# A change to a kernel

A Trainium2 kernel in raw Bass. Each change is traced through the code before it is run; then its result is given, and at the end why.

## The inputs

The reference program's inputs, by name, type and shape:

~~~text
L0_attn_a_x: float32 [4, 512, 128]
L0_attn_a_w_attn: float32 [128, 384]
L0_attn_a_w_proj: float32 [128, 128]
L0_attn_a_decay_raw: float32 [16]
L0_attn_b_xw: float32 [128]
L0_attn_b_rW: float32 [128, 128]
L0_attn_b_kW: float32 [128, 128]
L0_attn_b_vW: float32 [128, 128]
L0_attn_b_gW: float32 [128, 128]
L0_attn_b_r_la: float32 [64, 128]
L0_attn_b_r_lb: float32 [128, 64]
L0_attn_b_r_ll: float32 [128]
L0_attn_b_k_la: float32 [64, 128]
L0_attn_b_k_lb: float32 [128, 64]
L0_attn_b_k_ll: float32 [128]
L0_attn_b_v_la: float32 [64, 128]
L0_attn_b_v_lb: float32 [128, 64]
L0_attn_b_v_ll: float32 [128]
L0_attn_b_g_la: float32 [64, 128]
L0_attn_b_g_lb: float32 [128, 64]
L0_attn_b_g_ll: float32 [128]
L0_attn_b_d_la: float32 [64, 128]
L0_attn_b_d_lb: float32 [128, 64]
L0_attn_b_d_ll: float32 [128]
L0_attn_b_ln_w: float32 [8]
L0_attn_b_ln_b: float32 [8]
L0_attn_b_oW: float32 [128, 128]
L0_attn_b_init_state: float32 [16, 8, 8]
L0_attn_b_u: float32 [128]
L0_ffn_ln_g: float32 [128]
L0_ffn_ln_b: float32 [128]
L0_ffn_Wr: float32 [128, 7]
L0_ffn_W1: float32 [7, 128, 512]
L0_ffn_W3: float32 [7, 128, 512]
L0_ffn_W2: float32 [7, 512, 128]
L0_ffn_W1s: float32 [128, 512]
L0_ffn_W3s: float32 [128, 512]
L0_ffn_W2s: float32 [512, 128]
L1_attn_a_Wq: float32 [128, 1024]
L1_attn_a_Wkv: float32 [128, 128]
L1_attn_a_Wo: float32 [1024, 128]
L1_attn_b_w_qkv: float32 [128, 512]
L1_attn_b_b_qkv: float32 [512]
L1_attn_b_w_g: float32 [128, 256]
L1_attn_b_b_g: float32 [256]
L1_attn_b_w_p: float32 [256, 128]
L1_attn_b_b_p: float32 [128]
L1_ffn_gate_w: float32 [8, 128]
L1_ffn_w_gate: float32 [8, 128, 176]
L1_ffn_w_up: float32 [8, 128, 176]
L1_ffn_w_down: float32 [8, 176, 128]
L1_ffn_sw_gate: float32 [128, 176]
L1_ffn_sw_up: float32 [128, 176]
L1_ffn_sw_down: float32 [176, 128]
L1_ffn_shared_gate_w: float32 [1, 128]
~~~

## The kernel

This version passes the check below. Parts that the changes do not touch are left out, as marked.

~~~python
from contextlib import ExitStack
import concourse.bass as bass
from concourse import mybir
F32 = mybir.dt.float32
BF16 = mybir.dt.bfloat16
U32 = mybir.dt.uint32
ALU = mybir.AluOpType
ACT = mybir.ActivationFunctionType
AX = mybir.AxisListType
P = 128
B, T = 4, 512
TPB = T // P
NT = B * TPB
# ... lines 14 to 17 left out
A_HEADS, A_HD = 16, 8
W_HEADS, W_HD, LORA = 16, 8, 64
# ... lines 20 to 22 left out
M_HEADS, M_HD = 16, 64
# ... lines 24 to 31 left out
    def sb(self, name, shape, dt=F32):
        return self.ctx.enter_context(self.nc.sbuf_tensor(name, shape, dt, allow_name_mangling=True))
# ... lines 34 to 37 left out
        self.sem = ctx.enter_context(nc.semaphore(name))
        self.lead = self.base = lead
    def at(self, n):
        return self.base + n
    def passed(self, n):
        self.base += n
# ... lines 44 to 68 left out
def norm_transpose(nc, S, X, xnT, ident, twice=False, gain=None, shift=None, xn=None, logits=None, Wr=None, load=None, pad=None, came=None, here=None, feed=None):
    scale, offset = (1.0 + EPS, EPS * EPS) if twice else (1.0, EPS)
    with ExitStack() as ctx:
        room = Room(nc, ctx)
# ... lines 73 to 88 left out
        def _(dve):
# ... lines 90 to 108 left out
            for step in range(B + 1):
                b, done = step, step - 1
# ... lines 111 to 244 left out
        self.nc, self.X, self.Y, self.W, self.ident = nc, X, Y, W, ident
# ... lines 246 to 277 left out
def split3(own, nc, value, rest, hi, mid, lo):
    own.link(nc.vector.tensor_copy(hi, value))
    own.link(nc.vector.tensor_tensor(rest, value, hi, ALU.subtract))
    own.link(nc.vector.tensor_copy(mid, rest))
    return nc.vector.tensor_tensor(lo, rest, mid, ALU.subtract)
def routed_experts(nc, S, X, xnT, py, gateT, sel, Wg, Wu, Wd, E, FT, ident, C, loaded, loaded_at, store):
    EX = E + 1
    with ExitStack() as ctx:
        room = Room(nc, ctx)
# ... lines 287 to 298 left out
        have, expd, parted, gates_turned, gates_ready, opened, multiplied, spread = (
# ... lines 300 to 359 left out
        def _(act):
# ... lines 361 to 365 left out
            for f in range(FT):
# ... lines 367 to 372 left out
                if f == 5:
                    act.wait_ge(expd.sem, expd.at(1))
                    nc.scalar.activation(ex[:, :], ex[:, :], ACT.Exp)
                    nc.scalar.activation(sh[:, :], sh[:, :], ACT.Exp, scale=-1.0).then_inc(expd.sem, 1)
# ... lines 377 to 391 left out
        def _(dve):
# ... lines 393 to 415 left out
            nc.vector.tensor_tensor(ex[:, :], v2[:, :], v1[:, :], ALU.subtract).then_inc(expd.sem, 1)
            dve.wait_ge(expd.sem, expd.at(2))
# ... lines 418 to 425 left out
            split3(own, nc, comb[:, :, 0:EX], rest[:, :, 0:EX], *pv).then_inc(parted.sem, 1)
# ... lines 427 to 455 left out
def capacity_block(nc, S, X, xn, xnT, lp, Wg, Wu, Wd, gb, rows_in, outbox, ident, C, shared_here, all_here, clear_outbox, outbox_zeroed, back):
    E, FT, CAP = FF0_EXPERTS, FF0_DIM // P, FF0_CAPACITY
    TILES, PAIRS_ = 3 * FF0_EXPERTS, 2 * NT
# ... lines 459 to 465 left out
    with ExitStack() as ctx:
        room = Room(nc, ctx)
# ... lines 468 to 471 left out
        kept, place, gates, off = (room.sb(n, [P, PAIRS_]) for n in ("kept", "place", "gates", "off"))
        steps, tile_of = room.sb("steps", [P, PAIRS_, TILES + 1]), room.sb("tile_of", [P, PAIRS_, TILES])
        told, slot_of = room.sb("told", [P, PAIRS_, 2 * TILES]), room.sb("slot_of", [P, PAIRS_, P])
        second, first, missing = (room.sb(n, [P, TILES]) for n in ("second", "first", "missing"))
# ... lines 476 to 486 left out
        have, expd, chosen, counted, spread, inverted, known, targets = (
# ... lines 488 to 498 left out
        def _(sp):
            rows = rows_in.rearrange("(p n) d -> p n d", n=NT)
            for b in range(B):
                sp.dma_start(rows[:, b * TPB:(b + 1) * TPB, :], xn[:, b * TPB:(b + 1) * TPB, :]).then_inc(put_in.sem, 16)
            clear_outbox(sp)
            for half in range(2):
                sp.wait_ge(stored[half].sem, stored[half].at(PUT * puts(half)))
            rows = outbox.rearrange("(k p n) d -> p k n d", k=2, p=P)
            for b in range(B):
                sp.dma_start(back[:, :, b * TPB:(b + 1) * TPB, :], rows[:, :, b * TPB:(b + 1) * TPB, :]).then_inc(returned[b].sem, 16)
# ... lines 509 to 542 left out
        def _(pe):
# ... lines 544 to 552 left out
            def up(j, f):
                kind, i = jobs[j]
# ... lines 555 to 564 left out
                nc.tensor.matmul(pu[:, u % 2, 0:width[kind]], Wu[:, at:at + P], x, start=True, stop=True).then_inc(proj.sem, 1)
            def down_products(j):
                kind, i = jobs[j]
# ... lines 568 to 580 left out
            def count():
# ... lines 582 to 584 left out
                nc.tensor.matmul(tp[:, PAIRS_ * 8:2 * PAIRS_ * 8], C["ones"][:, :], flat, start=True, stop=True).then_inc(counted.sem, 1)
# ... lines 586 to 617 left out
        def _(act):
# ... lines 619 to 622 left out
            for j, (kind, i) in enumerate(jobs):
                if kind == "expert" and i == 0:
                    enter(j)
                for f in range(FT):
# ... lines 627 to 635 left out
                    if j == 0 and f == 3:
                        act.wait_ge(expd.sem, expd.at(1))
                        nc.scalar.activation(ex[:, :], ex[:, :], ACT.Exp).then_inc(expd.sem, 1)
# ... lines 639 to 641 left out
        def _(dve):
# ... lines 643 to 646 left out
            def take(j):
                kind, i = jobs[j]
# ... lines 649 to 677 left out
            nc.vector.tensor_tensor(ex[:, :], v2[:, :], v1[:, :], ALU.subtract).then_inc(expd.sem, 1)
# ... lines 679 to 700 left out
            dve.wait_ge(expd.sem, expd.at(2))
# ... lines 702 to 744 left out
    for half in range(2):
        stored[half].passed(PUT * puts(half))
def retention_project(nc, S, xnT, W, qT, kT, VG, here):
    with ExitStack() as ctx:
        room = Room(nc, ctx)
        t1, t2 = room.sb("t1", [P, T]), room.sb("t2", [P, T])
        qk = room.ps("qk", [P, 4, T])
        vg = room.ps("vg", [P, 4, 2, 256])
        qk_ready, rotated, vg_ready, vg_copied = (S[k] for k in ("qk_ready", "rotated", "vg_ready", "vg_copied"))
# ... lines 754 to 758 left out
        def _(pe):
            for b in range(B):
# ... lines 761 to 765 left out
                ins.then_inc(qk_ready.sem, 1)
                for t in range(TPB):
                    n = b * TPB + t
                    if n >= 4:
                        pe.wait_ge(vg_copied.sem, vg_copied.at(n - 3))
# ... lines 771 to 773 left out
                    ins.then_inc(vg_ready.sem, 1)
        @block.vector
        def _(dve):
            own = Steps(dve, S["dve"])
            for b in range(B):
                dve.wait_ge(qk_ready.sem, qk_ready.at(b + 1))
# ... lines 780 to 786 left out
                for n in range(b * TPB, (b + 1) * TPB):
                    dve.wait_ge(vg_ready.sem, vg_ready.at(n + 1))
                    nc.vector.tensor_tensor(VG[:, n, :, :], vg[:, n % 4, :, :], W["bvg"][:, :, :], ALU.add).then_inc(vg_copied.sem, 1)
# ... lines 790 to 794 left out
def retention_heads(nc, S, X, W, qT, kT, VG, ident):
# ... lines 796 to 798 left out
    PAIRS_ = TPB // 2
    with ExitStack() as ctx:
        room = Room(nc, ctx)
# ... lines 802 to 826 left out
        def _(pe):
# ... lines 828 to 842 left out
            def scores(g):
# ... lines 844 to 848 left out
                for c in range(2):
                    n = 2 * c2 + c
                    for i in range(2):
                        rows = slice(64 * f + 32 * i, 64 * f + 32 * (i + 1))
# ... lines 853 to 855 left out
            def cross(b, f):
# ... lines 857 to 864 left out
                ins.then_inc(crossed.sem, 1)
# ... lines 866 to 985 left out
        def _(pool):
            def decay_queries(b):
                if b >= 2:
                    pool.wait_ge(crossed.sem, crossed.at(2 * (b - 1)))
# ... lines 990 to 1008 left out
        def _(dve):
            own = Steps(dve, S["dve"])
            def scale_keys(b):
# ... lines 1012 to 1014 left out
                nc.vector.tensor_tensor(kd[:, :, :], kb[:, 0:(TPB - 1) * P].rearrange("p (m c) -> p m c", m=TPB - 1),
                                        W["kdec"][:, :].unsqueeze(1).broadcast_to([P, TPB - 1, P]), ALU.mult).then_inc(kscaled.sem, 1)
            def mask(b, first):
                dve.wait_ge(kv_ready.sem, kv_ready.at(2 * b + (1 if first else 2)))
                m = slice(0, 2) if first else slice(2, 3)
                k = 2 if first else 1
                if first and b >= 2:
                    dve.wait_ge(crossed.sem, crossed.at(2 * (b - 1)))
# ... lines 1023 to 1099 left out
def retention(nc, S, X, C, D, ident, feed):
    with ExitStack() as ctx:
        room = Room(nc, ctx)
# ... lines 1103 to 1109 left out
        big, made = S["big"], S["made"]
        small = S["small"]
        first = (("wqk", "re_wqk"), ("bqk", "re_bqk"), ("wv", "re_wv"), ("wg", "re_wg"), ("xq_cos", "xq_cos"), ("xq_sin", "xq_sin"),
# ... lines 1113 to 1115 left out
        def load(sp):
            for n, key in first:
                sp.dma_start(W[n][:, :] if len(W[n].shape) == 2 else W[n][:, :, :], D[key]).then_inc(big.sem, 16)
            for i, key in enumerate(("re_bv", "re_bg")):
                sp.dma_start(W["bvg"][:, i, :], D[key].broadcast_to([P, 256])).then_inc(big.sem, 16)
            for n, key in then:
                sp.dma_start(W[n][:, :] if len(W[n].shape) == 2 else W[n][:, :, :], D[key]).then_inc(small.sem, 16)
            sp.wait_ge(big.sem, big.at(16 * (len(first) + 2)))
        def pad(pool):
            nc.gpsimd.memset(W["one"][0:1, :], 1.0).then_inc(made.sem, 1)
            pool.wait_ge(made.sem, made.at(1))
        with ExitStack() as inner:
            xnT = Room(nc, inner).sb("xnT", [P, B * T])
# ... lines 1129 to 1131 left out
            retention_project(nc, S, xnT, W, qT, kT, VG, (small.sem, small.at(16 * len(then))))
            small.passed(16 * len(then))
        retention_heads(nc, S, X, W, qT, kT, VG, ident)
def recurrent(nc, S, X, C, D, ident, feed):
    DEC, V_, K, R, G_ = range(5)
    XW, U = 5, 6
    PAIRS_ = W_HD // 2
    SLOTS = B * PAIRS_
    with ExitStack() as ctx:
        room = Room(nc, ctx)
        xnT = room.sb("xnT", [P, B * T])
# ... lines 1143 to 1155 left out
        norm_transpose(nc, S, X, xnT, ident, load=load, feed=feed)
        dx, lerp = room.sb("dx", [P, B, T]), room.sb("lerp", [P, B, T])
        th, part = room.sb("th", [P, 2, T]), room.sb("part", [P, 5, T])
# ... lines 1159 to 1165 left out
        ph, pl, px, py = room.ps("ph", [P, 2, T]), room.ps("pl", [P, 2, T]), room.ps("px", [P, 3, T]), room.ps("py", [P, T])
# ... lines 1167 to 1173 left out
        with nc.Block() as block:
            @block.sync
            def _(sp):
                for b in range(B):
# ... lines 1178 to 1185 left out
                    for j in range(W_HD):
                        row = vd[b].rearrange("(h j) t -> h j t", j=W_HD)[:, j, :]
                        sp.dma_start(vb[:, b % 2, j, :], row.unsqueeze(1).broadcast_to([W_HEADS, W_HD, T])).then_inc(arrived[j // 2].sem, 16)
            @block.tensor
            def _(pe):
# ... lines 1191 to 1197 left out
                def low_decay(b):
# ... lines 1199 to 1201 left out
                    nc.tensor.matmul(ph[0:LORA, 1, :], la[:, DEC, :], part[:, DEC, :], start=False, stop=True).then_inc(low.sem, 1)
# ... lines 1203 to 1216 left out
                def project(b, n, bank):
                    pe.wait_ge(mixed.sem, mixed.at(5 * b + n + 1))
                    nc.tensor.matmul(px[:, bank, :], w[:, n - 1, :], xnT[:, b * T:(b + 1) * T], start=True, stop=False)
                    nc.tensor.matmul(px[:, bank, :], w[:, n - 1, :], part[:, n, :], start=False, stop=True).then_inc(projected.sem, 1)
# ... lines 1221 to 1279 left out
                for s in range(SLOTS + 4):
                    b, q = divmod(s, PAIRS_)
                    n, done = b + 1, b - 1
# ... lines 1283 to 1311 left out
            def _(act):
                def tanh(b, i):
# ... lines 1314 to 1316 left out
                    rows, bank = P if i < 2 else LORA, (0, 1, 1, 0)[i]
                    nc.scalar.activation(th[0:rows, bank, :], ph[0:rows, bank, :], ACT.Tanh).then_inc(tanhed.sem, 1)
# ... lines 1319 to 1334 left out
                def decays(b):
# ... lines 1336 to 1340 left out
                    nc.scalar.activation(dec[:, b % 2, :, 1:T + 1], e1[:, :].unsqueeze(1).broadcast_to([P, 2, T]), ACT.Exp, scale=-1.0).then_inc(decayed.sem, 1)
# ... lines 1342 to 1371 left out
                for s in range(SLOTS + 4):
                    b, q = divmod(s, PAIRS_)
                    n, done = b + 1, b - 1
# ... lines 1375 to 1403 left out
            def _(dve):
                x = xnT[:, :].rearrange("p (b t) -> p b t", b=B)
                def shift(lo, hi):
                    nc.vector.tensor_tensor(dx[:, lo:hi, 1:T], x[:, lo:hi, 0:T - 1], x[:, lo:hi, 1:T], ALU.subtract)
                    nc.vector.tensor_scalar(dx[:, lo:hi, 0:1], x[:, lo:hi, 0:1], -1.0, None, ALU.mult).then_inc(shifted.sem, 1)
                    dve.wait_ge(shifted.sem, shifted.at(1 if lo == 0 else 2))
                    nc.vector.scalar_tensor_tensor(lerp[:, lo:hi, :], dx[:, lo:hi, :], cols[:, XW:XW + 1], x[:, lo:hi, :], ALU.mult, ALU.add).then_inc(lerped.sem, 1)
                def mix(b, i):
# ... lines 1412 to 1415 left out
                    for p in range(2 * i, min(2 * i + 2, 5)):
                        nc.vector.scalar_tensor_tensor(part[:, p, :], pl[:, p % 2, :], cols[:, p:p + 1], dx[:, b, :], ALU.add, ALU.mult).then_inc(mixed.sem, 1)
# ... lines 1418 to 1429 left out
                def outer(s):
# ... lines 1431 to 1436 left out
                    nc.vector.tensor_tensor(kv[:, 2 * q:2 * q + 2, 1:T + 1], vb[:, b % 2, 2 * q:2 * q + 2, :],
                                            k[:, b % 2, :].unsqueeze(1).broadcast_to([P, 2, T]), ALU.mult).then_inc(timed.sem, 1)
# ... lines 1439 to 1475 left out
                for s in range(SLOTS + 4):
                    b, q = divmod(s, PAIRS_)
                    n, done = b + 1, b - 1
# ... lines 1479 to 1506 left out
def mqa_keys(nc, S, xnT, wk, wv, tables, kT, V):
    with ExitStack() as ctx:
        room = Room(nc, ctx)
# ... lines 1510 to 1512 left out
        qk_ready, rotated, vg_ready = S["qk_ready"], S["rotated"], S["vg_ready"]
        block = ctx.enter_context(nc.Block())
        @block.tensor
        def _(pe):
            for b in range(B):
# ... lines 1518 to 1521 left out
                ins.then_inc(qk_ready.sem, 1)
                if b == 1:
                    for n in range(NT):
                        ins = nc.tensor.matmul(vp[:, n, :], xnT[:, n * P:(n + 1) * P], wv[:, :], start=True, stop=True)
                    ins.then_inc(vg_ready.sem, 1)
        @block.scalar
        def _(act):
            act.wait_ge(vg_ready.sem, vg_ready.at(1))
# ... lines 1530 to 1532 left out
        def _(dve):
            own = Steps(dve, S["dve"])
            for b in range(B):
                dve.wait_ge(qk_ready.sem, qk_ready.at(b + 1))
# ... lines 1537 to 1542 left out
def mqa_heads(nc, S, xnT, wq, tables, kT, V, YT, C, ident):
    HP = M_HEADS // 2
    N = B * HP
    PIECES = (((3, 0),), ((2, 0), (0, 3 * P)), ((1, 0),))
    WIDTH = (T, T, 2 * P)
# ... lines 1548 to 1550 left out
    with ExitStack() as ctx:
        room = Room(nc, ctx)
# ... lines 1553 to 1559 left out
        projected, q_copied, rotated, scored, maxed, expd, scaled, turned, copied, valued, stored = (
# ... lines 1561 to 1563 left out
        def place(n):
            return n // HP, n % HP
# ... lines 1566 to 1577 left out
        def _(pe):
            def project(n):
# ... lines 1580 to 1582 left out
                nc.tensor.matmul(qp[:, :], wq[:, hp * P:(hp + 1) * P], xnT[:, b * T:(b + 1) * T], start=True, stop=True).then_inc(projected.sem, 1)
            def scores(s):
# ... lines 1585 to 1588 left out
                if s >= 2:
                    pe.wait_ge(expd.sem, expd.at(s - 1))
                for i, (qi, at) in enumerate(PIECES[u]):
                    w = (qi + 1) * P
                    for e in range(2):
                        rows = slice(e * M_HD, (e + 1) * M_HD)
                        nc.tensor.matmul(sc[:, s % 2, e, at:at + w], qT[rows, n % 3, qi * P:(qi + 1) * P], kT[rows, b, 0:w],
                                         start=(i == 0), stop=False)
                lo = WIDTH[u] - P * len(PIECES[u])
# ... lines 1598 to 1632 left out
        def _(act):
            def exponentials(s):
# ... lines 1635 to 1642 left out
                ins.then_inc(expd.sem, 1)
# ... lines 1644 to 1668 left out
        def _(dve):
# ... lines 1670 to 1682 left out
            def scale(s):
                dve.wait_ge(expd.sem, expd.at(s + 1))
# ... lines 1685 to 1687 left out
                for i, (qi, at) in enumerate(pieces):
# ... lines 1689 to 1693 left out
            def store(n):
                b, hp = place(n)
# ... lines 1696 to 1709 left out
    for s, n in ((projected, N), (q_copied, N), (rotated, N), (multiplied, 2 * N), (scored, STEPS), (maxed, STEPS), (expd, STEPS), (scaled, STEPS),
                 (turned, STEPS), (copied, STEPS), (valued, STEPS), (stored, N), (moved[0], SHIFT * (N // 2)), (moved[1], SHIFT * (N // 2))):
        s.passed(n)
def attention_mqa(nc, S, X, C, D, ident, feed, keep):
    KT = M_HEADS * M_HD // P
    with ExitStack() as ctx:
        room = Room(nc, keep)
# ... lines 1717 to 1719 left out
        with ExitStack() as inner:
            iroom = Room(nc, inner)
            xnT, kT, V = iroom.sb("xnT", [P, B * T]), iroom.sb("kT", [P, B, T]), iroom.sb("V", [P, NT, M_HD])
# ... lines 1723 to 1733 left out
            norm_transpose(nc, S, X, xnT, ident, load=load, feed=feed)
            big.passed(7 * 16)
            mqa_keys(nc, S, xnT, wk, wv, tables, kT, V)
            mqa_heads(nc, S, xnT, wq, tables, kT, V, YT, C, ident)
        here = small.sem, small.at(16)
        small.passed(16)
        return TurnedProjection(nc, S, X, YT, wo, KT, here)
RUNS = ((0, 3), (3, 2), (5, 1))
CUTS = tuple((i, n) for n, (_, many) in enumerate(RUNS) for i in range(many))
KC = len(CUTS) * A_HD
KM = KC + 3
A_PAIRS = A_HEADS // 2
PAIRS = B * A_PAIRS
# ... lines 1747 to 1774 stand in the diff
        pt = room.sb("pt", [P, 2, 2, 10 * P])
        o = room.sb("o", [P, 2, T])
        inv = room.sb("inv", [P, TPB, 4])
# ... lines 1778 to 1786 stand in the diff
                           "weighed", "a_weighed2", "a_valued", "a_normed", "a_oturned", "a_onormed"))
        loaded = S["loaded0"], S["loaded1"]
        logs, tables, kept = S["chosen"], S["counted"], S["parted"]
        block = ctx.enter_context(nc.Block())
        def batch(p):
            return p // A_PAIRS
        def at(p):
            return batch(p) % 2, p % A_PAIRS
# ... lines 1795 to 1802 left out
            return g if p % 2 == 0 and 0 <= g < GROUPS else None
        @block.sync
        def _(sp):
            def send_maxima(g):
                sp.wait_ge(rows_copied.sem, rows_copied.at(g + 1))
                slot, hp = at(2 * g)
                for part in range(3):
                    for e in range(2):
                        row = 64 * e + KC + part
# ... lines 1812 to 1845 stand in the diff
                if b >= 2:
                    pe.wait_ge(qk_copied.sem, qk_copied.at(b - 1))
                for i in range(2):
                    ins = nc.tensor.matmul(sc[:, b % 2, i, :], w[:, i * P:(i + 1) * P], xnT[:, b * T:(b + 1) * T], start=True, stop=True)
                ins.then_inc(qk_ready.sem, 1)
                if b >= 2:
                    pe.wait_ge(vg_copied.sem, vg_copied.at(b - 1))
                for t in range(TPB):
                    n = b * TPB + t
                    ins = nc.tensor.matmul(st[:, b % 2, t * P:(t + 1) * P], xnT[:, n * P:(n + 1) * P], w[:, 2 * P:3 * P], start=True, stop=True)
                ins.then_inc(vg_ready.sem, 1)
            def query(p, e, qi):
                slot, hp = at(p)
                return qs[64 * e:64 * e + KC, slot, hp, qi * P:(qi + 1) * P]
            def keys(p, e, w):
                slot, hp = at(p)
                return ks[64 * e:64 * e + KC, slot, hp, 0:w]
# ... lines 1863 to 1871 stand in the diff
                        pe.wait_ge(maxed.sem, maxed.at(3 * p))
                elif u == 1:
                    now = p - AHEAD
                    if turns(now - 1) is not None:
                        pe.wait_ge(rows_copied.sem, rows_copied.at(turns(now - 1) + 1))
                    elif tokens(now - 1) is not None:
                        pe.wait_ge(normed.sem, normed.at(tokens(now - 1) + 1))
                    elif p > 0:
                        pe.wait_ge(maxed.sem, maxed.at(3 * (p - 1) + 2))
                else:
                    pe.wait_ge(maxed.sem, maxed.at(3 * p + 1))
                if u == 0:
                    for e in range(2):
                        nc.tensor.matmul(sc[:, s, e, :], query(p, e, 3), keys(p, e, T), start=True, stop=False)
                    for e in range(2):
                        ins = nc.tensor.matmul(sc[:, s, e, 3 * P:T], C["identb"][:, :], C["above2"][:, 0:P], start=False, stop=True)
                elif u == 1:
# ... lines 1889 to 1892 left out
                    for e in range(2):
                        ins = nc.tensor.matmul(sc[:, s, e, 2 * P:T], C["identb"][:, :], C["above2"][:, :], start=False, stop=True)
                else:
                    for e in range(2):
                        nc.tensor.matmul(sc[:, s, e, 0:2 * P], query(p, e, 1), keys(p, e, 2 * P), start=True, stop=False)
                    for e in range(2):
                        ins = nc.tensor.matmul(sc[:, s, e, P:2 * P], C["identb"][:, :], C["above2"][:, 0:P], start=False, stop=True)
                ins.then_inc(scored.sem, 1)
            def crossed_scores(p, u):
# ... lines 1902 to 1904 left out
                if p == 0 and u == 0:
                    pe.wait_ge(vg_copied.sem, vg_copied.at(B))
                def piece(e, kj, column, start, stop):
                    n = 6 * p + 2 * u + e
                    w = T - kj * P
                    return nc.tensor.matmul(st[:, n % 3, column:column + w], ks[64 * e:64 * e + KM, slot, hp, kj * P:(kj + 1) * P],
                                            qs[64 * e:64 * e + KM, slot, hp, kj * P:T], start=start, stop=stop)
                def mask(e, column):
                    n = 6 * p + 2 * u + e
                    return nc.tensor.matmul(st[:, n % 3, column:column + P], C["identb"][:, :], C["below"][:, :], start=False, stop=True)
                for e in range(2):
                    n = 6 * p + 2 * u + e
                    if n >= 3:
                        pe.wait_ge(expd.sem, expd.at(n - 2))
                    ins = piece(e, u, 0, True, u == 0)
                    if u == 0:
                        ins.then_inc(crossed.sem, 1)
                if u == 1:
                    for e in range(2):
                        piece(e, 3, T - P, False, False)
                    for e in range(2):
                        mask(e, T - P).then_inc(crossed.sem, 1)
                if u == 2:
                    for e in range(2):
                        mask(e, 0).then_inc(crossed.sem, 1)
            def values(p, kj):
# ... lines 1931 to 1941 left out
                for e in range(2):
                    row = 32 * (2 * (p % 2) + e)
                    column = KEY_AT[kj]
                    ins = nc.tensor.matmul(ob[row:row + 32, kj * P:T],
                                           V[:, b * TPB + kj, h + e:h + e + 2, :].rearrange("p h c -> p (h c)"),
# ... lines 1947 to 1960 left out
            for p in steps:
# ... lines 1962 to 1974 left out
                if turns(p) is not None:
                    spare(p)
                    pe.wait_ge(cut_ready.sem, cut_ready.at(turns(p) + 1))
                    nc.tensor.transpose(mt, ncut[:, :, :, :, :].rearrange("p c e a q -> p (c e a q)"), C["identb"][:, :]).then_inc(turned.sem, 1)
# ... lines 1979 to 1986 left out
        def _(act):
            def exponential(p, u, e):
# ... lines 1989 to 1991 left out
                act.wait_ge(crossed.sem, crossed.at(n + 1))
                w = T if u < 2 else T // 2
                nc.scalar.activation(pt[:, p % 2, e, u * T:u * T + w], st[:, n % 3, 0:w], ACT.Exp).then_inc(expd.sem, 1)
            for b in range(B):
                act.wait_ge(qk_ready.sem, qk_ready.at(b + 1))
                if b >= 2:
                    act.wait_ge(parts_cut.sem, parts_cut.at(b - 1))
                nc.scalar.activation(qk[:, b % 2, 0, :], sc[:, b % 2, 0, :], ACT.Copy, scale=float(A_HD) ** -0.5)
                nc.scalar.activation(qk[:, b % 2, 1, :], sc[:, b % 2, 1, :], ACT.Copy).then_inc(qk_copied.sem, 1)
                act.wait_ge(vg_ready.sem, vg_ready.at(b + 1))
                nc.scalar.activation(V[:, b * TPB:(b + 1) * TPB, 0:A_HEADS, 0:A_HD],
                                     st[:, b % 2, :].rearrange("p (n h c) -> p n h c", h=A_HEADS, c=A_HD), ACT.Copy).then_inc(vg_copied.sem, 1)
            act.wait_ge(expd0.sem, expd0.at(1))
            nc.scalar.activation(dt[:, :], dt[:, :], ACT.Exp, scale=-1.0).then_inc(expd0.sem, 1)
            act.wait_ge(expd0.sem, expd0.at(2))
            nc.scalar.activation(dt[:, :], dt[:, :], ACT.Ln, bias=1.0).then_inc(expd0.sem, 1)
            act.wait_ge(expd0.sem, expd0.at(4))
            for h in range(A_HEADS):
                nc.scalar.activation(weight[:, h, :], log_dist[:, :], ACT.Ln, scale=softplus[:, h:h + 1], bias=1.0).then_inc(logs.sem, 1)
            act.wait_ge(logs.sem, logs.at(A_HEADS))
            for h in range(0, A_HEADS, 4):
                w4 = weight[:, h:h + 4, :]
                nc.scalar.activation(w4, w4, ACT.Exp, scale=-1.0).then_inc(tables.sem, 1)
            nc.scalar.preload_act_table(ACT.Exp)
            for p in steps:
# ... lines 2017 to 2020 left out
                if turns(p) is not None:
# ... lines 2022 to 2025 left out
                    nc.scalar.activation(rows[:, :], mt, ACT.Copy).then_inc(rows_copied.sem, 1)
# ... lines 2027 to 2033 left out
        def _(pool):
            def mask_tables():
                for i in range(A_HEADS // 4):
                    pool.wait_ge(tables.sem, tables.at(i + 1))
                    near = weight[:, 4 * i:4 * i + 4, 0:P]
                    nc.gpsimd.tensor_tensor(near, near, keep[:, :].unsqueeze(1).broadcast_to([P, 4, P]), ALU.mult).then_inc(kept.sem, 1)
# ... lines 2040 to 2051 left out
            def weigh(p):
                h = 2 * (p % A_PAIRS)
                for kj, unit in ((3, 1), (2, 2)):
                    pool.wait_ge(expd.sem, expd.at(6 * p + 2 * unit + 2))
                    column, wd = KEY_AT[kj], T - kj * P
                    q = pt[:, p % 2, :, column:column + wd]
                    nc.gpsimd.tensor_tensor(q, q, weight[:, h:h + 2, 0:wd], ALU.mult).then_inc(weighed2.sem, 1)
# ... lines 2059 to 2062 left out
                    weigh(p + 1)
                if ahead(p) and (p + AHEAD) % 2:
                    cut((p + AHEAD) // 2)
            own.close()
        @block.vector
        def _(dve):
            own = Steps(dve, S["dve"])
            own.link(nc.vector.tensor_scalar(dt[:, :], drow[:, :], -1.0, None, ALU.mult))
            nc.vector.tensor_tensor(dt[:, :], dt[:, :], drow[:, :], ALU.max).then_inc(expd0.sem, 1)
# ... lines 2072 to 2081 stand in the diff
                    nc.vector.tensor_tensor(softplus[:, :], softplus[:, :], dt[:, :], ALU.add).then_inc(expd0.sem, 1)
            def largest(p, u):
                dve.wait_ge(scored.sem, scored.at(3 * p + u + 1))
                pp, s, half = p % 2, u % 2, p // 2 % 2
                if u == 0 and pp == 0 and p >= 4:
                    dve.wait_ge(cut_ready.sem, cut_ready.at(p // 2 - 1))
                if u == 0:
                    ins = nc.vector.tensor_reduce(nmax[:, half, :, pp, 3], sc[:, s, :, :], AX.X, ALU.max, negate=True)
                elif u == 1:
                    nc.vector.tensor_reduce(nmax[:, half, :, pp, 2], sc[:, s, :, 0:3 * P], AX.X, ALU.max, negate=True)
                    ins = nc.vector.tensor_reduce(nmax[:, half, :, pp, 0], sc[:, s, :, 3 * P:T], AX.X, ALU.max, negate=True)
                else:
                    ins = nc.vector.tensor_reduce(nmax[:, half, :, pp, 1], sc[:, s, :, 0:2 * P], AX.X, ALU.max, negate=True)
                ins.then_inc(maxed.sem, 1)
            def weigh(p, kj):
                h = 2 * (p % A_PAIRS)
                dve.wait_ge(expd.sem, expd.at(6 * p + 2 * kj + 2))
                column, wd = KEY_AT[kj], T - kj * P
                q = pt[:, p % 2, :, column:column + wd]
                nc.vector.scalar_tensor_tensor(q, q, 3e38, weight[:, h:h + 2, 0:wd], ALU.min, ALU.mult).then_inc(weighed.sem, 1)
            def normalise(g):
                dve.wait_ge(o_turned.sem, o_turned.at(g + 1))
                own.link(nc.vector.reciprocal(inv[:, :, :], tok[:, :, :, A_HD]))
                b, gq = g // GPB, g % GPB
                nc.vector.tensor_tensor(Y[:, b * TPB:(b + 1) * TPB, 32 * gq:32 * (gq + 1)].rearrange("p n (j d) -> p n j d", d=A_HD),
                                        tok[:, :, :, 0:A_HD], inv[:, :, :].unsqueeze(3).broadcast_to([P, TPB, 4, A_HD]), ALU.mult).then_inc(normed.sem, 1)
            for p in steps:
# ... lines 2109 to 2112 left out
                if ahead(p):
                    largest(p + AHEAD, 0)
                if 0 <= p + 1 < PAIRS:
                    weigh(p + 1, 0)
                if ahead(p):
                    largest(p + AHEAD, 1)
                if 0 <= p + 1 < PAIRS:
                    weigh(p + 1, 1)
                if ahead(p):
# ... lines 2122 to 2133 stand in the diff
                 (kept, A_HEADS // 4)):
        s.passed(n)
def attention_decay(nc, S, X, C, D, ident, opening, load_constants, came, keep):
# ... lines 2137 to 2143 stand in the diff
            V, weight = iroom.sb("V", [P, NT, A_HEADS + 1, V_W]), iroom.sb("weight", [P, A_HEADS, T])
            softplus, log_dist, keep = iroom.sb("softplus", [P, A_HEADS]), iroom.sb("log_dist", [P, T]), iroom.sb("keep", [P, P])
            qs, ks = (iroom.sb(n, [P, 2, A_PAIRS, T], BF16) for n in ("qs", "ks"))
            xnT, w = iroom.sb("xnT", [P, B * T]), iroom.sb("w", [P, 3 * P])
            drow = iroom.sb("drow", [P, A_HEADS])
            def pad(pool):
                nc.gpsimd.memset(V[:, :, :, :], 1.0).then_inc(padded.sem, 1)
                pool.wait_ge(padded.sem, padded.at(1))
            def load(sp):
                sp.dma_start(w[:, :], D["at_w"]).then_inc(big.sem, 16)
                for slot in range(2):
                    for e in range(2):
                        sp.dma_start(ks[64 * e + KC:64 * e + KM, slot, :, :].rearrange("p h t -> p (h t)"), ones).then_inc(big.sem, 16)
                sp.dma_start(drow[:, :], D["at_decay"].broadcast_to([P, A_HEADS])).then_inc(big.sem, 16)
                sp.dma_start(log_dist[:, :], D["log_dist"]).then_inc(big.sem, 16)
                sp.dma_start(keep[:, :], D["keep"]).then_inc(big.sem, 16)
                sp.dma_start(wo[:, :, :], D["at_wo"].rearrange("p (a n) -> p a n", a=1)).then_inc(big.sem, 16)
                load_constants(sp)
                sp.wait_ge(big.sem, big.at(9 * 16))
            ones = D["ones"].rearrange("a b -> (a b)")[0:3 * A_PAIRS * T].rearrange("(r n) -> r n", r=3)
            opening(pad)
            padded.passed(1)
            norm_transpose(nc, S, X, xnT, ident, load=load, came=came)
# ... lines 2167 to 2173 stand in the diff
    with ExitStack() as ctx:
        room = Room(nc, ctx)
        Wg, Wu, Wd = room.sb("Wg", [P, F]), room.sb("Wu", [P, F]), room.sb("Wd", [P, F // P, P])
        Wr, gb = room.sb("Wr", [P, E]), room.sb("gb", [P, 2])
        xn, xnT = room.sb("xn", [P, NT, P]), room.sb("xnT", [P, B * T])
        small, big, first = S["small"], S["big"], S["made"]
        def load(sp):
            sp.dma_start(gb[:, :], D["ff0_gb"]).then_inc(small.sem, 16)
            sp.dma_start(Wr[:, :], D["ff0_wr"]).then_inc(small.sem, 16)
            for done, cols in ((first, slice(E * FF0_DIM, F)), (big, slice(0, E * FF0_DIM))):
                tiles = slice(cols.start // P, cols.stop // P)
                for dst, src in ((Wg, D["ff0_wg"]), (Wu, D["ff0_wu"])):
                    sp.dma_start(dst[:, cols], src[:, cols]).then_inc(done.sem, 16)
                sp.dma_start(Wd[:, tiles, :], D["ff0_wd"][:, tiles, :]).then_inc(done.sem, 16)
        lp = room.ps("lp", [P, T])
        norm_transpose(nc, S, X, xnT, ident, True, gb[:, 0:1], gb[:, 1:2], xn, lp[:, 0:NT * 16].rearrange("p (n e) -> p n e", e=16), Wr,
                       load, here=(small.sem, small.at(32)), feed=feed)
        small.passed(32)
        capacity_block(nc, S, X, xn, xnT, lp, Wg, Wu, Wd, gb, D["rows_in"][turn], D["outbox"][turn], ident, C, (first.sem, first.at(48)), (big.sem, big.at(48)),
                       lambda sp: clear(sp, turn), D["zeroed"][turn], D["back"])
        big.passed(48)
        first.passed(48)
    return RowsReturned(nc, S, X, D["back"])
def ffn1(nc, S, X, C, D, ident, feed, store=None):
    E, F = FF1_EXPERTS, (FF1_EXPERTS + 1) * FF1_DIM
    FT = -(-F // P)
    with ExitStack() as ctx:
        room = Room(nc, ctx)
        Wg, Wu, Wd = room.sb("Wg", [P, FT * P]), room.sb("Wu", [P, FT * P]), room.sb("Wd", [P, FT, P])
        Wr, sel = room.sb("Wr", [P, E + 1]), room.sb("sel", [96, FT * P], BF16)
        xnT, gateT = room.sb("xnT", [P, B * T]), room.sb("gateT", [96, B * T], BF16)
# ... lines 2205 to 2218 left out
        py = room.ps("py", [P, T])
        norm_transpose(nc, S, X, xnT, ident, logits=py[:, 0:NT * 16].rearrange("p (n e) -> p n e", e=16), Wr=Wr,
# ... lines 2221 to 2223 left out
        routed_experts(nc, S, X, xnT, py, gateT, sel, Wg, Wu, Wd, E, FT, ident, C, big.sem, big.at(80), store)
        big.passed(80)
SIGNALS = ["dve", "act", "pe", "var", "std", "norm", "turned", "copied", "pready", "padded", "have", "expd", "chosen",
           "counted", "parted", "proj", "silu", "hidden", "down", "small", "big", "wpad",
           "centred", "squared", "gated", "made", "qk_ready", "rotated", "vg_ready", "vg_copied",
# ... lines 2229 to 2241 left out
def mixed_model(nc, D, out):
    with ExitStack() as ctx:
        room = Room(nc, ctx)
        X = room.sb("X", [P, NT, P])
        ident = room.sb("ident", [P, P])
        C = {name: room.sb(name, shape, dt) for name, shape, dt in (
# ... lines 2248 to 2253 left out
        D["rows_in"] = [nc.dram_tensor(f"rows_in{i}", (B * T, P), F32, kind="Internal").ap() for i in range(turns)]
        D["outbox"] = [nc.dram_tensor(f"outbox{i}", (2 * B * T, P), F32, kind="Internal").ap() for i in range(turns)]
        cleared = ctx.enter_context(nc.semaphore("cleared"))
        start = ctx.enter_context(nc.semaphore("start"))
        stored = ctx.enter_context(nc.semaphore("stored"))
        S = {name: Signal(nc, ctx, "s_" + name, LEAD if name in LOOPED else 0) for name in SIGNALS}
# ... lines 2260 to 2264 left out
        def clear(sp, turn):
            sp.wait_ge(cleared, 1)
            flat = D["outbox"][turn].rearrange("(p r) d -> p (r d)", p=P)
            for lo in range(0, flat.shape[1], 1024):
                sp.dma_start(flat[:, lo:lo + 1024], zeros[:, :]).then_inc(zeroed[turn], 16)
# ... lines 2270 to 2282 left out
                            sp.dma_start(ident[:, :], D["ident"]).then_inc(came[b].sem, 16)
# ... lines 2284 to 2297 left out
        def load_constants(sp):
            for name in C:
                sp.dma_start(C[name][:, :], D[name]).then_inc(start, 16)
            sp.wait_ge(start, 16 * len(C))
# ... lines 2302 to 2314 left out
        for n, layer in enumerate(LAYERS):
            keep = ExitStack()
# ... lines 2317 to 2337 left out
def constants():
# ... lines 2339 to 2356 left out
        for part in range(3):
# ... lines 2358 to 2369 left out
    half = P // 2
# ... lines 2371 to 2461 left out
~~~

## The check

Each version is built for the chip and then run in the instruction-level simulator with its race detector on. The run must end, and the outputs must be finite and agree with the reference within bounds. A version can fail by a data race, a semaphore race, a deadlock, NaN or inf, wrong values, a read of memory that it has not written, or a refusal by the build. The simulator fills memory that was never written with NaN and refuses most reads of bytes that still belong to an earlier tile.

## Change 1, to the kernel above

~~~diff
--- before.py
+++ after.py
@@ -1747,28 +1747,27 @@
 GROUPS = PAIRS // 2
 GPB = A_PAIRS // 2
 AHEAD = 5
-PER_LOAD = 2 * 2 * len(RUNS) * 16
-PER_STORE = 2 * 2 * 16
+PER_LOAD = 2 * 2 * len(CUTS) * 16
 PER_SEND = 2 * 3 * 16
 V_W = 16
 KEY_AT = (0, T, 2 * T, 2 * T - P)
-def load_parts(sp, done, b, run, qs, ks, parts_q, parts_k, lo=0, hi=A_PAIRS):
+def place_part(queue, done, b, e, i, run, stacked, cut2):
     first, many = RUNS[run]
-    for e in range(2):
-        rows = slice(64 * e + first * A_HD, 64 * e + (first + many) * A_HD)
-        sp.dma_start(qs[rows, b % 2, lo:hi, :].rearrange("p h t -> p (h t)"),
-                     parts_q[b, e, 0:many, :, lo * T:hi * T].rearrange("c d n -> (c d) n")).then_inc(done.sem, 16)
-        sp.dma_start(ks[rows, b % 2, lo:hi, :].rearrange("p h t -> p (h t)"),
-                     parts_k[b, e, run, :, lo * T:hi * T].unsqueeze(0).broadcast_to([many, A_HD, (hi - lo) * T])).then_inc(done.sem, 16)
+    base = 64 * e + first * A_HD
+    for n in range(many):
+        part = (n, run)[i]
+        rows = slice(base + n * A_HD, base + (n + 1) * A_HD)
+        queue.dma_start(stacked[rows, b % 2, :, :],
+                        cut2[64 * e:64 * e + 64, b, i, part, :].rearrange("(d h) t -> d h t", d=A_HD)).then_inc(done.sem, 16)
 def divide(own, nc, y, d):
     own.link(nc.vector.reciprocal(d, d))
     nc.vector.tensor_tensor(y, y, d, ALU.mult)
-def decay_heads(nc, S, xnT, w, drow, softplus, V, qs, ks, parts_q, parts_k, log_dist, keep, weight, Y, C, ident):
+def decay_heads(nc, S, xnT, w, drow, softplus, V, qs, ks, log_dist, keep, weight, Y, C, ident):
     with ExitStack() as ctx:
         room = Room(nc, ctx)
         dt = room.sb("dt", [P, A_HEADS])
         qk, rest2 = room.sb("qk", [P, 2, 2, T]), room.sb("rest2", [P, 2, T])
-        cut2 = room.sb("cut2", [P, 2, 2, 3, T], BF16)
+        cut2 = room.sb("cut2", [P, B, 2, 3, T], BF16)
         nmax, rest = room.sb("nmax", [P, 2, 2, 2, TPB]), room.sb("rest", [P, 2, 2, TPB])
         ncut = room.sb("ncut", [P, 3, 2, 2, TPB], BF16)
         rows = room.sb("rows", [3 * 4 * TPB, P], BF16)
@@ -1778,9 +1777,8 @@
         sc, st, ob = room.ps("sc", [P, 2, 2, T]), room.ps("st", [P, 3, T]), room.ps("ob", [P, T])
         mt = sc[0:3 * 4 * TPB, 1, 0, 0:P // 2].bitcast(BF16)
         tok = sc[:, 1, 0, :].rearrange("p (n j r) -> p n j r", n=TPB, j=4)
-        (qk_ready, qk_copied, parts_cut, vg_ready, vg_copied, expd0) = (
-            S[k] for k in ("qk_ready", "qk_copied", "made", "vg_ready", "vg_copied", "expd"))
-        cut_stored = S["cut_stored0"], S["cut_stored1"]
+        (qk_ready, qk_copied, parts_cut, q_cut, vg_ready, vg_copied, expd0) = (
+            S[k] for k in ("qk_ready", "qk_copied", "made", "cut_stored0", "vg_ready", "vg_copied", "expd"))
         (scored, maxed, cut_ready, turned, rows_copied, rows_sent, crossed, expd, weighed, weighed2, valued, o_copied,
          o_turned, normed) = (
             S[k] for k in ("a_scored", "a_maxed", "cut_ready", "a_turned", "a_copied", "a_rows", "a_crossed", "a_expd",
@@ -1812,34 +1810,26 @@
                         src = part * 16 + e * 8
                         sp.dma_start(qs[row:row + 1, slot, hp:hp + 2, :].rearrange("p h (q t) -> p (h q) t", t=P),
                                      rows[src:src + 8, :]).then_inc(rows_sent.sem, 16)
-            def send_parts(b):
-                sp.wait_ge(parts_cut.sem, parts_cut.at(b + 1))
-                for e in range(2):
-                    for i, dram in enumerate((parts_q, parts_k)):
-                        sp.dma_start(dram[b, e, :, :, :].rearrange("c d (h t) -> (d h) c t", t=T),
-                                     cut2[64 * e:64 * e + 64, b % 2, i, :, :]).then_inc(cut_stored[b % 2].sem, 16)
-            def load_half(b, half, run):
-                lo = half * A_PAIRS // 2
-                load_parts(sp, loaded[half], b, run, qs, ks, parts_q, parts_k, lo, lo + A_PAIRS // 2)
-            send_parts(0)
-            send_parts(1)
-            sp.wait_ge(cut_stored[0].sem, cut_stored[0].at(PER_STORE))
-            for half in range(2):
+            def place(b, e, i, run):
+                place_part(sp, loaded[b % 2], b, e, i, run, (qs, ks)[i], cut2)
+            sp.wait_ge(q_cut.sem, q_cut.at(1))
+            for e in range(2):
                 for run in range(len(RUNS)):
-                    load_half(0, half, run)
+                    place(0, e, 0, run)
+            sp.wait_ge(parts_cut.sem, parts_cut.at(1))
+            for run in range(len(RUNS)):
+                place(0, 0, 1, run)
             for g in range(GROUPS):
                 send_maxima(g)
                 nb, step = g // GPB + 1, g % GPB
                 if nb < B:
                     if step == 0:
-                        sp.wait_ge(cut_stored[nb % 2].sem, cut_stored[nb % 2].at(PER_STORE * (nb // 2 + 1)))
-                    if step % 2 == 0 and nb >= 2:
-                        free = (nb - 2) * A_PAIRS + (step // 2 + 1) * A_PAIRS // 2
-                        sp.wait_ge(crossed.sem, crossed.at(6 * free))
-                    for run in ((0,), (1, 2))[step % 2]:
-                        load_half(nb, step // 2, run)
-                if g in (2, 3):
-                    send_parts(g)
+                        sp.wait_ge(parts_cut.sem, parts_cut.at(nb + 1))
+                    if step == 1 and nb >= 2:
+                        sp.wait_ge(crossed.sem, crossed.at(6 * A_PAIRS * (nb - 1)))
+                    for e, i, run in ((), ((0, 0, 0),), ((0, 0, 1), (0, 0, 2), (0, 1, 0), (0, 1, 1), (0, 1, 2), (1, 0, 0), (1, 0, 1)),
+                                      ((1, 0, 2), (1, 1, 0), (1, 1, 1), (1, 1, 2)))[step]:
+                        place(nb, e, i, run)
         @block.tensor
         def _(pe):
             def project(b):
@@ -1863,9 +1853,8 @@
             def scores(p, u):
                 s = u % 2
                 if u == 0:
-                    half, first = divmod(p % A_PAIRS, A_PAIRS // 2)
-                    if first == 0:
-                        pe.wait_ge(loaded[half].sem, loaded[half].at(PER_LOAD * (batch(p) + 1)))
+                    if p % A_PAIRS == 0:
+                        pe.wait_ge(loaded[batch(p) % 2].sem, loaded[batch(p) % 2].at(PER_LOAD * (batch(p) // 2 + 1)))
                     if p == 0:
                         pe.wait_ge(qk_copied.sem, qk_copied.at(B))
                     else:
@@ -2072,10 +2061,10 @@
             own.link(nc.vector.tensor_scalar(softplus[:, :], drow[:, :], 0.0, None, ALU.max))
             for b in range(B):
                 dve.wait_ge(qk_copied.sem, qk_copied.at(b + 1))
-                if b >= 2:
-                    dve.wait_ge(cut_stored[b % 2].sem, cut_stored[b % 2].at(PER_STORE * (b // 2)))
-                c = cut2[:, b % 2, :, :, :]
-                split3(own, nc, qk[:, b % 2, :, :], rest2[:, :, :], c[:, :, 0, :], c[:, :, 1, :], c[:, :, 2, :]).then_inc(parts_cut.sem, 1)
+                for i, done in enumerate((q_cut, parts_cut)):
+                    c = cut2[:, b, i, :, :]
+                    split3(own, nc, qk[:, b % 2, i, :], rest2[:, i, :], c[:, 0, :], c[:, 1, :], c[:, 2, :]).then_inc(done.sem, 1)
+                dve.wait_ge(q_cut.sem, q_cut.at(b + 1))
                 dve.wait_ge(parts_cut.sem, parts_cut.at(b + 1))
                 if b == 2:
                     dve.wait_ge(expd0.sem, expd0.at(3))
@@ -2122,12 +2111,10 @@
                     largest(p + AHEAD, 2)
             normalise(GROUPS - 1)
             own.close()
-    for s in (qk_ready, qk_copied, parts_cut, vg_ready, vg_copied):
+    for s in (qk_ready, qk_copied, parts_cut, q_cut, vg_ready, vg_copied):
         s.passed(B)
-    for half in cut_stored:
-        half.passed(PER_STORE * (B // 2))
     for half in loaded:
-        half.passed(PER_LOAD * B)
+        half.passed(PER_LOAD * (B // 2))
     for s, n in ((expd0, 4), (scored, 3 * PAIRS), (maxed, 3 * PAIRS), (cut_ready, GROUPS), (turned, GROUPS), (rows_copied, GROUPS),
                  (rows_sent, PER_SEND * GROUPS), (crossed, 6 * PAIRS), (expd, 6 * PAIRS), (weighed, 2 * PAIRS), (weighed2, 2 * PAIRS),
                  (valued, PAIRS), (o_copied, GROUPS), (o_turned, GROUPS), (normed, GROUPS), (logs, A_HEADS), (tables, A_HEADS // 4),
@@ -2137,7 +2124,6 @@
     with ExitStack() as ctx:
         room = Room(nc, keep)
         Y, wo = room.sb("Y", [P, NT, P]), room.sb("wo", [P, 1, P])
-        parts_q, parts_k = (nc.dram_tensor(n, (B, 2, 3, A_HD, A_PAIRS * T), BF16, kind="Internal").ap() for n in ("parts_q", "parts_k"))
         big, padded = S["big"], S["wpad"]
         with ExitStack() as inner:
             iroom = Room(nc, inner)
@@ -2167,7 +2153,7 @@
             big.passed(9 * 16)
             for b, c in enumerate(came):
                 c.passed(32 if b == 0 else 16)
-            decay_heads(nc, S, xnT, w, drow, softplus, V, qs, ks, parts_q, parts_k, log_dist, keep, weight, Y, C, ident)
+            decay_heads(nc, S, xnT, w, drow, softplus, V, qs, ks, log_dist, keep, weight, Y, C, ident)
         return RowProjection(nc, S, X, Y, wo, ident)
 def ffn0(nc, S, X, C, D, ident, turn, clear, feed):
     E, F = FF0_EXPERTS, (FF0_EXPERTS + 1) * FF0_DIM
~~~

### Trace

1. Hunks in order.
   - Constants: `PER_LOAD` is now `2 * 2 * len(CUTS) * 16`, and `PER_STORE` is gone.
   - `load_parts` is replaced by `place_part`, which copies SBUF `cut2` to SBUF `qs`/`ks` with one DMA per cut.
   - `decay_heads` loses `parts_q` and `parts_k`. `cut2` grows from 2 to B = 4 batch slots.
   - Signals: `q_cut` takes "cut_stored0", and the pair `cut_stored` goes.
   - Sync block: `send_parts` and `load_half` go, and `place` comes in with a new schedule.
   - `scores`: one wait per batch on `loaded[batch(p) % 2]`.
   - Vector: the split of q and the split of k are separate, each with its own increment. The wait on `cut_stored` goes.
   - Tail: the `passed` amounts change.
   - `attention_decay`: the DRAM tensors and the two arguments go.

2. Constants. `RUNS = ((0, 3), (3, 2), (5, 1))`, so `CUTS` has 3 + 2 + 1 = 6 entries. `PER_LOAD` = 4 * 6 * 16 = 384. `place_part` issues `many` DMAs of 16 for one (e, i, run). The three runs of one (e, i) therefore give 6 * 16 = 96, and four (e, i) pairs give 384. The constant equals a complete batch.

3. Shapes in `place_part`. The destination rows are `base + n * 8` to `+8`, with `base = 64 * e + first * 8`. Over the runs this covers rows 0 to 47 of each half, which is `KC` = 48. The destination `[8, 8, 512]` matches the source `[64, 512]` rearranged to `[8, 8, 512]`, and both are BF16. For i = 0 the part index is n, for i = 1 it is run. That is what the removed code did with `0:many` and with the broadcast of `run`. The maxima rows 48 to 50 are not touched.

4. Is the source view legal? `"(d h) t -> d h t"` on partitions makes dim 1 step one whole partition. The Trainium skill's DMA page says that an SBUF-side pattern whose non-leading dim steps whole partitions builds and runs but mis-addresses on the chip, since partitions come from dim 0 only. It names a compiler refusal only for the plain transposed form. Whether the simulator reads the view flat or along the partition is not settled by the printed code. This stays a real risk of wrong bytes or of a refused read.

5. Space. `cut2` was 2 * 2 * 3 * 512 * 2 = 12288 bytes per partition and is now 24576. The larger printed buffers, with `weight` at 32768, `qs` and `ks` at 32768 together, `pt` at 20480 and `V` at 17408, give roughly 170 KiB. The constants are left out, so no exact total can be formed. Nothing printed puts this over the limit.

6. Vector split. For b = 0, `split3` on i = 0 reads `qk[:, 0, 0, :]`, writes `cut2[:, 0, 0]` and raises `q_cut` to 1. The i = 1 call raises `parts_cut` to 1. The two calls use different halves of `rest2`, and both increments are awaited before b = 1. Does ACT overwrite `qk` too soon? For b = 2 ACT waits for `parts_cut.at(1)`. The q split stands earlier on the in-order Vector queue, and its last subtract comes before three linked steps of the k split. The later split cannot reach its end first, so this closes. `cut2` has one slot per batch, so dropping the store wait is covered by the larger buffer.

7. Sync schedule, batch 0. `sp.wait_ge(q_cut.sem, q_cut.at(1))` is followed by `for e in range(2): for run in range(len(RUNS)): place(0, e, 0, run)`. That issues (0,0,*) and (1,0,*), which is 12 DMAs, and `loaded[0]` gains 192. Then `sp.wait_ge(parts_cut.sem, parts_cut.at(1))` and `for run in range(len(RUNS)): place(0, 0, 1, run)` issue (0,1,*), which is 6 DMAs and 96 more. `loaded[0]` stands at 288.

8. Where are the three runs of (e = 1, i = 1) for batch 0? No line of the sync preamble issues them. `place_part` takes a `queue`, which hints at a second issuing engine. The name is new in this diff, though, and no hunk touches the scalar or Pool block, so no unchanged line can call it. The only caller is `place` on `sp`. The count for batch 0 is 288 against 384.

9. Sync loop. For g = 0 to 3, nb = 1. Step 0 issues nothing, step 1 issues (0,0,0), step 2 issues seven triples and step 3 issues four. That is 12 of 12 triples, so batch 1 gives 384 on `loaded[1]`. Later batches use the same complete table. The first further increment of `loaded[0]` is nb = 2 at g = 5.

10. Does the Tensor engine get past p = 0? `pe.wait_ge(loaded[0].sem, loaded[0].at(PER_LOAD * 1))` asks for base + 384, while 288 is all that arrives. SP is meanwhile in `send_maxima(0)`, at `sp.wait_ge(rows_copied.sem, rows_copied.at(1))`. `rows_copied` needs the transpose `turned`, which needs `cut_ready`. That is built from `nmax`, which `largest` writes only after `scored`. `scored` comes from `scores(0, 0)`, which is behind the `loaded[0]` wait. The cycle is closed: SP cannot reach g = 5 to add the increments of batch 2, and PE cannot issue its first score.

11. Could a leftover value meet the wait? `Signal.at` adds the base, and the tail advances `loaded` by `PER_LOAD * (B // 2)` = 768. The printed lines give two complete batches per semaphore except batch 0, so nothing supplies the missing 96 early. The slot reuse wait `crossed.at(6 * A_PAIRS * (nb - 1))` at nb = 2 asks for 48, all crossed products of batch 0. It is sound but never reached.

12. Weighing. The three missing placements leave `loaded[0]` 96 short, and the stop follows on every schedule. The partition-stepping source of step 4 would act earlier in time, but its effect in the simulator is uncertain. The forecast is a hang in the first decay attention layer, with Tensor at the `loaded[0]` wait and SP at `rows_copied`.

Verdict before the run: it deadlocks (chance of passing: 3 in 100).

### Result

The version was refused by the build.

~~~text
AssertionError: Cannot rearrange SBTensorHandle or PSumTensorHandle across different partitions
  line 1802, in decay_heads: @block.sync
  line 1818, in _: place(0, e, 0, run)
  line 1814, in place: place_part(sp, loaded[b % 2], b, e, i, run, (qs, ks)[i], cut2)
  line 1761, in place_part: cut2[64 * e:64 * e + 64, b, i, part, :].rearrange("(d h) t -> d h t", d=A_HD)).then_inc(done.sem, 16)
~~~

## Trying a fix

The message refuses `.rearrange("(d h) t -> d h t", d=A_HD)` on `cut2[64 * e:64 * e + 64, b, i, part, :]`, reached through `place(0, e, 0, run)`. Step 4 named this view: its 64 partitions become two dims. The slice itself already lists rows in (d, h) order, so the source needs no view, and `send_maxima` already pairs `[8, 128]` rows with a `[1, 8, 128]` target. The refusal hides more. Step 8 holds: batch 0 lacks its three placements for e = 1, i = 1. The table also puts four triples at step 3, behind `rows_copied.at(4)` for batch 1. Pairs 6 and 7 feed that turn, which likely stands after `scores(8, 0)`, while `scores(8, 0)` needs the whole batch. A repair supplies the three placements and finishes each batch at step 2.

~~~diff
--- before.py
+++ after.py
@@ -1759,5 +1759,5 @@
         rows = slice(base + n * A_HD, base + (n + 1) * A_HD)
         queue.dma_start(stacked[rows, b % 2, :, :],
-                        cut2[64 * e:64 * e + 64, b, i, part, :].rearrange("(d h) t -> d h t", d=A_HD)).then_inc(done.sem, 16)
+                        cut2[64 * e:64 * e + 64, b, i, part, :]).then_inc(done.sem, 16)
 def divide(own, nc, y, d):
     own.link(nc.vector.reciprocal(d, d))
@@ -1818,6 +1818,7 @@
                     place(0, e, 0, run)
             sp.wait_ge(parts_cut.sem, parts_cut.at(1))
-            for run in range(len(RUNS)):
-                place(0, 0, 1, run)
+            for e in range(2):
+                for run in range(len(RUNS)):
+                    place(0, e, 1, run)
             for g in range(GROUPS):
                 send_maxima(g)
@@ -1828,6 +1829,6 @@
                     if step == 1 and nb >= 2:
                         sp.wait_ge(crossed.sem, crossed.at(6 * A_PAIRS * (nb - 1)))
-                    for e, i, run in ((), ((0, 0, 0),), ((0, 0, 1), (0, 0, 2), (0, 1, 0), (0, 1, 1), (0, 1, 2), (1, 0, 0), (1, 0, 1)),
-                                      ((1, 0, 2), (1, 1, 0), (1, 1, 1), (1, 1, 2)))[step]:
+                    for e, i, run in ((), ((0, 0, 0),), ((0, 0, 1), (0, 0, 2), (0, 1, 0), (0, 1, 1), (0, 1, 2), (1, 0, 0), (1, 0, 1),
+                                                         (1, 0, 2), (1, 1, 0), (1, 1, 1), (1, 1, 2)), ())[step]:
                         place(nb, e, i, run)
         @block.tensor
~~~

The source keeps its partitions in dim 0, so the refused view is gone, and both sides hold 32768 elements in the same order. Batch 0 now reaches 384, and every later batch is complete two groups into its predecessor's last half. The main risk is a check of `[8, 8, 512]` against `[64, 512]`, since `send_maxima` differs only by a dim of one. The doubled `cut2` may also exceed the space. A pass is more likely than not. Chance of passing: 62 in 100.

The patched version passed the check.

The pass confirms that `[64, 512]` is accepted against `[8, 8, 512]` and that `cut2` fits; it was not run on a chip. The patch cures the fault for the check. Moving four triples to step 2 rests on a guess at left-out lines, was not tested alone, and gives up part of the spread over the groups. "Two groups into its predecessor's last half" is false: step 2 is the first group of that half.

## Why change 1 failed

The deciding rule comes from the message: this builder lets no `rearrange` split the partition axis of an `SBTensorHandle` or `PSumTensorHandle`, and it objects while the sync block is traced, before any wait. Before the change the comparable regrouping, `"c d (h t) -> (d h) c t"`, was applied to the DRAM tensors, and `cut2` was only sliced.

A second rule holds for the counts: a wait for a full batch is met only if every placement is issued before the issuing queue waits for something that depends on that batch. `load_half` had issued all of batch 0 before the first `send_maxima`.

On a chip. The build refuses this version, so no program exists and nothing reaches a chip.

The trace in hindsight. Step 4 quoted the right pattern but left it open: "Whether the simulator reads the view flat or along the partition is not settled". It took for granted that the build would accept the view, and step 12 ranked it below a hang. The Trainium skill's DMA page says such a view builds and runs but mis-addresses; here the `rearrange` call itself is refused. The printed kernel offered a hint: its visible SBUF regroupings keep `p` as an untouched leading axis, and only DRAM views split or merge what becomes partitions. Whatever the view's meaning, a build check comes before any wait, so it should have ranked first.

The counts of steps 7 to 10 hold, and the cycle follows from them, but no run showed that deadlock: the refusal came first, and the patched version supplies the missing 96. Step 9 counted the table's triples without asking whether the four at step 3 come in time for the next batch's first score. The printed lines do not settle that, and no run tested it.

To carry over. When a change replaces a DRAM bounce by a direct SBUF-to-SBUF DMA, check every `rearrange` moved onto the SBUF side: one that splits the partition axis of an `SBTensorHandle` is refused by this builder, before any semaphore count matters. Then count the placements of each batch against its wait.
